# A change to a kernel

A Trainium2 kernel in raw Bass. Each change is traced through the code before it is run; then its result is given, and at the end why.

## The inputs

From the reference program:

~~~python
kernel_name = 'mk_seq_postln_d2_jaxref_r8_3ea232'
~~~

The reference program's inputs, by name, type and shape:

~~~text
L0_attn_x: float32 [4, 512, 256]
L0_attn_wq: float32 [256, 256]
L0_attn_wk: float32 [256, 64]
L0_attn_wv: float32 [256, 64]
L0_attn_wo: float32 [256, 256]
L0_attn_sink: float32 [1, 16, 1, 1]
L0_ffn_w_gate: int8 [256, 1024]
L0_ffn_w_up: int8 [256, 1024]
L0_ffn_w_down: int8 [1024, 256]
L0_ffn_s_gate: float32 [1024]
L0_ffn_s_up: float32 [1024]
L0_ffn_s_down: float32 [256]
L1_attn_w_qkv: float32 [768, 256]
L1_attn_b_qkv: float32 [768]
L1_attn_w_out: float32 [256, 256]
L1_attn_b_out: float32 [256]
L1_ffn_gate_w: float32 [16, 256]
L1_ffn_w1: bfloat16 [16, 176, 256]
L1_ffn_w2: bfloat16 [16, 256, 176]
L1_ffn_w3: bfloat16 [16, 176, 256]
L1_ffn_sw1: bfloat16 [352, 256]
L1_ffn_sw2: bfloat16 [256, 352]
L1_ffn_sw3: bfloat16 [352, 256]
~~~

## The kernel

This version passes the check below. Parts that the changes do not touch are left out, as marked.

~~~python
import numpy as np
import concourse.bass as bass
from concourse import mybir
from contextlib import ExitStack
F32, F32R, BF16 = mybir.dt.float32, mybir.dt.float32r, mybir.dt.bfloat16
I8, I32, U32 = mybir.dt.int8, mybir.dt.int32, mybir.dt.uint32
ALU = mybir.AluOpType
ACT = mybir.ActivationFunctionType
AX = mybir.AxisListType
P = 128
B, T, C = 4, 512, 256
NT, KC = T // P, C // P
H, HD = 16, 16
KVH0 = 4
HALF_WINDOW = 64
NG, GH = 4, 4
NQKV = (C + 2 * KVH0 * HD, 3 * C)
QKH = (H + KVH0, 2 * H)
INTER = 1024
NI = INTER // P
E, I = 16, 176
SHARED = 2
NE = E + SHARED
IH = I // 2
TOK = B * T
CX = C + 2
TT = B * NT
NS = (2 * TOK + E * (P - 1)) // P
EPS = 1e-5
SCALE = HD ** -0.5
MASKED = -1e30
STACK = 64
SHIFT = 3 * HD
PAIRS = H // 2
def key_tile_queries(layer, kt):
    if layer == 1:
        return kt * P, T - kt * P
    lo, hi = max(0, kt * P - HALF_WINDOW), min(T, (kt + 1) * P + HALF_WINDOW)
    return lo, hi - lo
def query_tile_keys(layer, t):
    if layer == 1:
        return 0, (t + 1) * P
    return key_tile_queries(0, t)
def unseen(layer, kt):
    if layer == 1:
        return [(kt * P, (kt + 1) * P, 0, 1)]
    q0, n = key_tile_queries(0, kt)
    middle = kt * P + HALF_WINDOW
    return [(q0, middle, q0 + HALF_WINDOW - kt * P, 1), (middle, q0 + n, 0, -1)]
PARTS = ([[(0, 0), (1, 192)], [(2, 0), (3, 256)]],
         [[(0, 0)], [(1, 0), (3, 384)], [(2, 0)]])
PART_COLS = tuple([sum(key_tile_queries(l, kt)[1] for kt, _ in part) for part in PARTS[l]] for l in (0, 1))
PROB_BUFS = 3
IDLE_HEAD, IDLE_STACK, IDLE_TAIL, IDLE_FFN = 6, 6, 4, 4
IDLE_LOAD, IDLE_IN_HEAD, IDLE_IN_STACK = 8, 2, 4
PV_LAG = 6
SHIFT_AT = 2
MAX_HEADS = tuple([min(GH, 512 // query_tile_keys(l, t)[1]) for t in range(NT)] for l in (0, 1))
MAX_ITEMS = tuple([(t, j) for t in range(NT) for j in range(GH // MAX_HEADS[l][t])] for l in (0, 1))
SUM_BANKS = ((0, 1, 2, 3), (4, 5, 2, 3), (0, 1, 5, 0))
K_BANK = (4, 6)
class Signal:
    def __init__(self, sem, per, primed=0, before=0):
        self.sem, self.per, self.primed, self.before = sem, per, primed, before
    def at(self, turn, n):
        return self.sem, turn * self.per + (n + self.before + self.primed)
PEELED = 7
STEPS = 8
STEP_TURNS = (NS - PEELED) // STEPS
def run_steps(eng, step):
    assert PEELED + STEPS * STEP_TURNS == NS
    def straight(q):
        step(q, q % 4, lambda stage: 0 <= q - stage < NS, lambda stage: (q - stage) // 4)
    for q in range(PEELED):
        straight(q)
    for m in range(STEP_TURNS):
        for i in range(PEELED, PEELED + STEPS):
            step(m * STEPS + i, i % 4, lambda stage: True, lambda stage: m * (STEPS // 4) + (i - stage) // 4)
    for q in range(NS, NS + 3):
        straight(q)
def rotary_tables():
    half = HD // 2
    inv = (np.float32(1.0) / np.float32(10000.0) ** (np.arange(half, dtype=np.float32) / np.float32(half))).astype(np.float32)
    f = np.arange(T, dtype=np.float32)[:, None] * inv[None, :]
    c, s = np.cos(f).astype(np.float32), np.sin(f).astype(np.float32)
    cos = np.stack([c, c], -1).reshape(T, HD)
    sin = np.stack([-s, s], -1).reshape(T, HD)
    return np.ascontiguousarray(np.concatenate([cos, sin], 1))
def build(nc, x, wqkv0, wo0, sink, w_gate, w_up, w_down, s_gate, s_up, s_down,
          wqkv1, b_qkv, wo1, b_out, gate_w, w13, w2, rotary, out):
    ctx = ExitStack()
    scope = [ctx]
    def sb(name, shape, dt=F32):
        return scope[-1].enter_context(nc.sbuf_tensor(name, shape, dt))
    def signal(name, per, primed=0):
        return Signal(ctx.enter_context(nc.semaphore(name)), per, primed)
    def staged(name, *raises):
        sem = ctx.enter_context(nc.semaphore(name))
        return [Signal(sem, sum(raises), 0, sum(raises[:i])) for i in range(len(raises))]
    xs_dram = nc.dram_tensor("slot_x", (NS * P, CX), F32, kind="Internal").ap()
    ys_dram = nc.dram_tensor("token_y", (2 * TOK + 2 * NS * P, C), F32, kind="Internal").ap()
    with ctx:
        ps = ctx.enter_context(nc.psum_tensor("ps", [P, 8, 512], F32))
        ident = sb("ident", [P, P])
        ident_r = sb("ident_r", [P, P], F32R)
        ident_b = sb("ident_b", [P, P], BF16)
# ... lines 107 to 234 left out
        HEAD_SLOT = NG + 2 - HEAD_STEPS // N1
# ... lines 236 to 244 left out
        SPLITS = ("o0", "x1", "x2", "o1")
# ... lines 246 to 248 left out
        qkv, roped, st_hi, st_lo, v_put = (staged(n, k, k) for n, k in (
            ("qkv", NT), ("roped", NT), ("st_hi", 2 * NT), ("st_lo", 2 * NT), ("v_put", NT)))
# ... lines 251 to 261 left out
        proj = staged("proj", NT, NT)
        var_done, rstd_done = (staged(n, NT, NT, NT) for n in ("var", "rstd"))
# ... lines 264 to 269 left out
        dve_step = signal("dve_step", DVE_STEPS)
# ... lines 271 to 295 left out
        def _(sp):
# ... lines 297 to 301 left out
            def batch(b, last):
                for l in (0, 1):
# ... lines 304 to 308 left out
                    if l == 0 and not last:
# ... lines 310 to 343 left out
        def _(pool):
# ... lines 345 to 439 left out
            def batch(b, last):
                def rstd_of(i):
                    for t in range(NT):
                        pool.wait_ge(*var_done[i].at(b, t + 1))
# ... lines 444 to 451 left out
                for l in (0, 1):
                    if l == 1 and last:
# ... lines 454 to 458 left out
                    for g in range(NG):
                        for p, part in enumerate(PARTS[l]):
# ... lines 461 to 471 left out
                            if l == 1 and g + 2 >= HEAD_SLOT and not last:
                                head_step(b + 1, (g + 2 - HEAD_SLOT) * N1 + p)
                    if l == 1 and last:
# ... lines 475 to 513 left out
        def _(act):
# ... lines 515 to 517 left out
            act.dma_start(sg_sb[:], s_gate).then_inc(consts_in.sem, 16)
            act.dma_start(su_sb[:], s_up).then_inc(consts_in.sem, 16)
            act.dma_start(sd_sb[:], s_down.partition_broadcast(P)).then_inc(consts_in.sem, 16)
            act.dma_start(gw_raw[:], gate_w.rearrange("(k p) e -> p k e", p=P)).then_inc(gw_in.sem, 16)
            def load_table(i, func):
                act.activation(table_out[:, i:i + 1], table_in[:], func)
            act.wait_ge(start_dve.sem, 1)
            load_table(3, ACT.Exp)
            for row in (0, 32):
                act.dma_start(bias_raw[row:row + 1, 0:3 * C], b_qkv.unsqueeze(0)).then_inc(bias_in.sem, 16)
                act.dma_start(bias_raw[row:row + 1, 3 * C:4 * C], b_out.unsqueeze(0)).then_inc(bias_in.sem, 16)
            act.wait_ge(w_in[0].sem, 16)
            act.activation(wqkv_s[0][:, 0, :, :], w_raw[0][:], ACT.Copy).then_inc(w_hi.sem, 1)
            def split_hi(b, n, t, bank0=6):
                act.wait_ge(*tr[n].at(b, t + 1))
                act.activation(xT[:, 0, :, t * P:(t + 1) * P],
                               ps[:, bank0 + t % 2, 0:C].rearrange("p (k q) -> p k q", k=KC),
                               ACT.Copy).then_inc(hi[n].sem, 1)
            def logits_out(turn):
                act.wait_ge(*logits.at(turn, 1))
                act.activation(logit_all[:, turn * NT:(turn + 1) * NT, :], ps[:, 0, 0:NT * E].rearrange("p (t e) -> p t e", e=E), ACT.Copy).then_inc(logit_kept.sem, 1)
            def head_step(b, k):
                if k < NT:
                    split_hi(b, "x0", k, bank0=0)
                if 1 <= k <= NT:
                    act.wait_ge(*qkv[0].at(b, k))
                    act.activation(qkv_tile(0, k - 1), ps[:, 2, 0:NQKV[0]], ACT.Copy).then_inc(qkv_out.sem, 1)
            def stack(b, l, t):
                act.wait_ge(*roped[l].at(b, t + 1))
                if t >= 1:
                    act.wait_ge(*q_tr[l].at(b, t))
                q = rot_tile(l, t)[:, 0:C].rearrange("p (h d) -> p h d", d=HD)
                act.activation(q_st[l][:, :, 0:2 * HD].rearrange("p h (r d) -> p h r d", r=2),
                               q.unsqueeze(2).to_broadcast([P, H, 2, HD]), ACT.Copy).then_inc(st_hi[l].sem, 1)
                if t >= 1:
                    act.wait_ge(*k_tr[l].at(b, t))
                nk = QKH[l] - H
                k = rot_tile(l, t)[:, C:C + nk * HD].rearrange("p (h d) -> p h d", d=HD)
                if l == 1:
                    kd = k_st[:, :, 0:4 * HD].rearrange("p h (r d) -> p h r d", r=2)[:, :, :, 0:HD]
                    act.activation(kd, k.unsqueeze(2).to_broadcast([P, H, 2, HD]), ACT.Copy).then_inc(st_hi[l].sem, 1)
                else:
                    kk = k_st[:, 0:2 * KVH0, :].rearrange("p (h r) s -> p h r s", r=2)
# ... lines 561 to 568 stand in the diff
                               ACT.Copy).then_inc(q_out[l].sem, 1)
                n_blk = (KVH0, PAIRS)[l]
                act.wait_ge(*k_tr[l].at(b, t + 1))
                act.activation(kT[STACK:P, 1:2 * n_blk:2, t * P:(t + 1) * P],
                               ps[STACK:P, K_BANK[l]:K_BANK[l] + 2, :].rearrange("p a (n q) -> p (a n) q", q=P)[:, 0:n_blk, :],
                               ACT.Copy).then_inc(k_odd[l].sem, 1)
            def batch(b, last):
                def norm(i, t):
                    act.wait_ge(*rstd_done[i].at(b, t + 1))
                    act.activation(x_all[:, b * NT + t, 0:C], x_all[:, b * NT + t, 0:C], ACT.Identity, bias=shift[:, t:t + 1],
                                   scale=rstd[:, t:t + 1]).then_inc(normed[i].sem, 1)
                def norm_split(i, n):
                    norm(i, 0)
                    for t in range(1, NT):
                        norm(i, t)
                        split_hi(b, n, t - 1)
                    split_hi(b, n, NT - 1)
                def attention(l):
                    n_parts = len(PARTS[l])
                    if l == 1:
                        if b == 0:
                            act.wait_ge(made.sem, MADE)
                        norm_split(1, "x2")
                        for t in range(NT):
                            act.wait_ge(*qkv[1].at(b, t + 1))
# ... lines 594 to 599 stand in the diff
                        if g >= 2:
                            act.wait_ge(*sh_row[g - 2][l].at(b, 2 * 16))
                        act.activation(shift_row[:, g % 2, :], ps[0:GH, 7, :], ACT.Copy).then_inc(sh_out[l].sem, 1)
                    def oT_copy(g):
                        act.wait_ge(*pv[l].at(b, (g + 1) * n_parts))
                        if g >= 1:
                            act.wait_ge(*o_tr[l].at(b, g))
                        act.activation(oT[:], ps[:, 6, :], ACT.Copy).then_inc(oT_out[l].sem, 1)
                    for s in range(NG + 2):
                        if l == 0 and b == 0 and s == 2:
                            act.wait_ge(w_lo.sem, 4)
                            act.wait_ge(bias_split.sem, 4)
                        if s == 1:
                            shift_out(0)
                        if l == 0 and s < 2 and b >= 1:
                            for t in (2 * s, 2 * s + 1):
                                split_hi(b - 1, "x3", t, bank0=4)
                        if l == 0 and s == NG + 1 and b >= 1:
                            logits_out(b - 1)
                        g = s - 2
                        if g < 0:
                            continue
                        for p in range(n_parts):
                            n = PART_COLS[l][p]
                            part = g * n_parts + p
                            if part >= PROB_BUFS:
                                act.wait_ge(*pv[l].at(b, part - PROB_BUFS + 1))
                            for j in range(GH):
                                i = part * GH + j
                                act.wait_ge(*scored[l].at(b, i + 1))
                                act.activation(prob[:, part % PROB_BUFS, j, 0:n], ps[:, 3 + i % 3, 0:n], ACT.Exp,
                                               scale=SCALE).then_inc(exped[l].sem, 1)
                                if p == 0 and j == SHIFT_AT - 1 and s <= NG:
                                    shift_out(s - 1)
                                if p == 1 and j == 1 and g >= 1:
                                    oT_copy(g - 1)
                            if l == 1 and s >= HEAD_SLOT and not last:
# ... lines 637 to 645 stand in the diff
                    act.wait_ge(*gated.at(b, m + 1))
                    if m >= 2:
                        act.wait_ge(*fused.at(b, m - 1))
                    act.activation(gate_sb[:, m % 2, :], ps[:, m % 2, :], ACT.Silu,
                                   scale=sg_sb[:, m:m + 1]).then_inc(silued.sem, 1)
                    if m >= 1:
                        act.wait_ge(*fused.at(b, m))
                        act.activation(fT[:, 0, m - 1, :], fuse_sb[:, (m - 1) % 2, :], ACT.Copy).then_inc(f_hi.sem, 1)
                act.wait_ge(*fused.at(b, NI))
# ... lines 655 to 664 stand in the diff
                head_step(0, k)
            act.wait_ge(made.sem, MADE_EARLY)
# ... lines 667 to 672 stand in the diff
            batch(B - 1, True)
            for t in range(NT):
                split_hi(B - 1, "x3", t, bank0=4)
            logits_out(B - 1)
            act.wait_ge(*logit_kept.at(B - 1, 1))
            act.activation(score[:], logit_all[:], ACT.Exp, scale=-1.0).then_inc(exp_l.sem, 1)
            load_table(2, ACT.Silu)
            def shared_in_hi(t):
                act.wait_ge(xg_tr.sem, t + 1)
                act.activation(xgT[:, 0, :, t % 4 * P:(t % 4 + 1) * P],
                               ps[:, (2, 7)[t % 2], 0:C].rearrange("p (k q) -> p k q", k=KC), ACT.Copy).then_inc(xg_hi.sem, 1)
            shared_in_hi(0)
            shared_in_hi(1)
            for u in range(U + 1):
                if u % 2 == 0 and u // 2 + 2 < TT:
                    shared_in_hi(u // 2 + 2)
                if u < U:
                    act.wait_ge(sh_up.sem, u + 1)
                    act.activation(act_a[:, u % 2, :], ps[:, u % 2, 0:I], ACT.Silu).then_inc(sh_silu.sem, 1)
                if u >= 1:
                    act.wait_ge(sh_htr.sem, u)
                    act.activation(hT[:, (u - 1) % 2, 0, :, :],
                                   ps[0:IH, 3 + (u - 1) % 2, 0:2 * P].rearrange("p (k q) -> p k q", k=2),
                                   ACT.Copy).then_inc(sh_hhi.sem, 1)
                if u < U:
                    if u == 0:
                        act.wait_ge(slotted.sem, 1)
                    act.activation(diag_w[:, u // 2, u % 2, :], ident[:], ACT.Copy,
                                   scale=topw_all[:, u // 2, u % 2:u % 2 + 1]).then_inc(diag_put.sem, 1)
            def scalar_step(q, r, on, before):
                if on(0):
                    act.wait_ge(xs_tr.sem, q + 1)
                    act.activation(xsT[:, r % 2, 0, :, :], ps[:, 3 + r % 2, 0:C].rearrange("p (k n) -> p k n", k=KC),
                                   ACT.Copy).then_inc(xs_hi.sem, 1)
                if on(1):
                    act.wait_ge(e_up.sem, q)
                    act.activation(act_a[:, (r - 1) % 2, :], ps[:, (r - 1) % 2, 0:I], ACT.Silu).then_inc(e_silu.sem, 1)
                if on(2):
                    act.wait_ge(e_htr.sem, q - 1)
                    act.activation(hT[:, (r - 2) % 2, 0, :, :], ps[0:IH, 5 + (r - 2) % 2, 0:2 * P].rearrange("p (k n) -> p k n", k=2),
                                   ACT.Copy).then_inc(e_hhi.sem, 1)
            run_steps(act, scalar_step)
            y_rows = ys_dram[0:2 * TOK, :].rearrange("(t p k) c -> p t k c", p=P, k=2)
# ... lines 716 to 725 left out
        def _(dve):
# ... lines 727 to 736 left out
            def split_lo(b, n, t, bank0=6):
                dve.wait_ge(*hi[n].at(b, t + 1))
                dve.tensor_tensor(out=xT[:, 1, :, t * P:(t + 1) * P],
                                  in0=ps[:, bank0 + t % 2, 0:C].rearrange("p (k q) -> p k q", k=KC),
                                  in1=xT[:, 0, :, t * P:(t + 1) * P].bitcast(F32),
                                  op=ALU.subtract).then_inc(lo[n].sem, 1)
# ... lines 743 to 772 left out
            def stack(b, l, t):
                nk = QKH[l] - H
                dve.wait_ge(*roped[l].at(b, t + 1))
                dve.wait_ge(*st_hi[l].at(b, 2 * t + 1))
                q = rot_tile(l, t)[:, 0:C].rearrange("p (h d) -> p h d", d=HD)
                dve.tensor_tensor(out=q_st[l][:, :, 2 * HD:3 * HD], in0=q, in1=q_st[l][:, :, 0:HD].bitcast(F32),
                                  op=ALU.subtract).then_inc(st_lo[l].sem, 1)
                dve.wait_ge(*st_hi[l].at(b, 2 * t + 2))
                k = rot_tile(l, t)[:, C:C + nk * HD].rearrange("p (h d) -> p h d", d=HD)
                if l == 1:
                    dve.tensor_tensor(out=k_st[:, :, HD:2 * HD], in0=k, in1=k_st[:, :, 0:HD].bitcast(F32),
                                      op=ALU.subtract).then_inc(st_lo[l].sem, 1)
                else:
                    kk = k_st[:, 0:2 * KVH0, :].rearrange("p (h r) s -> p h r s", r=2)
                    dve.tensor_tensor(out=kk[:, :, :, HD:2 * HD], in0=k.unsqueeze(2).to_broadcast([P, KVH0, 2, HD]),
                                      in1=kk[:, :, :, 0:HD].bitcast(F32), op=ALU.subtract).then_inc(st_lo[l].sem, 1)
                if t >= 1:
                    k_copy(b, l, t - 1)
            def k_copy(b, l, t):
                n_blk = (KVH0, PAIRS)[l]
                dve.wait_ge(*k_tr[l].at(b, t + 1))
                dve.tensor_copy(kT[0:STACK, 0:2 * n_blk:2, t * P:(t + 1) * P],
                                ps[0:STACK, K_BANK[l]:K_BANK[l] + 2, :].rearrange("p a (n q) -> p (a n) q", q=P)[:, 0:n_blk, :]
                                ).then_inc(k_even[l].sem, 1)
            def head_step(b, k):
                if k < NT:
                    split_lo(b, "x0", k, bank0=0)
                if k >= 2:
                    rope(b, 0, k - 2)
            def batch(b, last):
                steps = [0]
                def then(ins, carrier=False):
                    steps[0] += 1
                    ins.then_inc(dve_step.sem, 1)
                    dve.wait_ge(*dve_step.at(b, steps[0]))
                    if carrier:
                        dve.memset(carry[:, 0:1], 0.0)
                def norm(i, ready, scale):
                    for t in range(NT):
                        dve.wait_ge(*ready.at(b, t + 1))
                        y = ps[:, SUM_BANKS[i][t], 0:C]
                        if scale is not None:
                            then(dve.tensor_tensor(out=y_tmp[:, t % 2, :], in0=y, in1=scale, op=ALU.mult))
                            y = y_tmp[:, t % 2, :]
                        then(dve.tensor_tensor(out=x_tile(b, t), in0=y, in1=x_tile(b, t), op=ALU.add))
                        then(dve.bn_stats(out=stats[:, t, :], in_=x_tile(b, t)), carrier=True)
# ... lines 819 to 831 stand in the diff
                        rope(b, 1, 0)
                        for t in range(NT):
                            if t + 1 < NT:
                                rope(b, 1, t + 1)
                            stack(b, 1, t)
                        k_copy(b, 1, NT - 1)
                    def normalise(g):
                        dve.wait_ge(*o_tr[l].at(b, g + 1))
                        o4 = ps[:, 7, :].rearrange("p (t h d) -> p t h d", t=NT, d=32)
                        dve.reciprocal(rden[:], o4[:, :, :, HD]).then_inc(rden_done[l].sem, 1)
                        dve.wait_ge(*rden_done[l].at(b, g + 1))
                        dve.tensor_tensor(
                            out=o_sb[:, :, g * GH * HD:(g + 1) * GH * HD].rearrange("p t (h d) -> p t h d", d=HD),
                            in0=o4[:, :, :, 0:HD], in1=rden[:].unsqueeze(3).to_broadcast([P, NT, GH, HD]),
                            op=ALU.mult).then_inc(o_put[l].sem, 1)
                    for s in range(NG + 2):
                        if s < NG:
                            for i, (t, j) in enumerate(MAX_ITEMS[l]):
                                n = query_tile_keys(l, t)[1]
                                mh = MAX_HEADS[l][t]
                                k = s * n_items + i
                                dve.wait_ge(*raw_score[l].at(b, k + 1))
                                dve.tensor_reduce(out=negmax[:, t, s * GH + j * mh:s * GH + (j + 1) * mh],
                                                  in_=ps[:, k % 3, 0:mh * n].rearrange("p (h n) -> p h n", n=n),
                                                  axis=AX.X, op=ALU.max, negate=True).then_inc(maxed[l].sem, 1)
                        if l == 0 and s < 2 and b >= 1:
                            for t in (2 * s, 2 * s + 1):
                                split_lo(b - 1, "x3", t, bank0=4)
                        ahead = l == 1 and s >= HEAD_SLOT and not last
                        if ahead:
                            head_step(b + 1, (s - HEAD_SLOT) * N1)
                        if s >= 3:
                            normalise(s - 3)
# ... lines 865 to 872 stand in the diff
                for m in range(NI):
                    dve.wait_ge(*silued.at(b, m + 1))
                    dve.wait_ge(*upped.at(b, m + 1))
                    if m >= 2:
                        dve.wait_ge(*f_lo.at(b, m - 1))
                    dve.scalar_tensor_tensor(out=fuse_sb[:, m % 2, :], in0=ps[:, 2 + m % 2, :], scalar=su_sb[:, m:m + 1],
                                             in1=gate_sb[:, m % 2, :], op0=ALU.mult, op1=ALU.mult).then_inc(fused.sem, 1)
                norm(1, down, sd_sb[:])
                if b == 0:
                    dve.wait_ge(made.sem, MADE)
                attention(1)
                norm(2, proj[1], None)
                assert steps[0] == DVE_STEPS, steps[0]
            for k in range(HEAD_STEPS):
                head_step(0, k)
            dve.wait_ge(made.sem, MADE_EARLY)
            dve.wait_ge(start_dve.sem, 2)
            for t in range(NT):
                stack(0, 0, t)
            k_copy(0, 0, NT - 1)
            for b in range(B - 1):
                batch(b, False)
            batch(B - 1, True)
            for t in range(NT):
                split_lo(B - 1, "x3", t, bank0=4)
            n_place = [0]
            def after(ins):
                n_place[0] += 1
                ins.then_inc(place.sem, 1)
                dve.wait_ge(place.sem, n_place[0])
            dve.wait_ge(exp_l.sem, 1)
            after(dve.tensor_scalar(out=score[:], in0=score[:], scalar1=1.0, scalar2=None, op0=ALU.add))
            after(dve.reciprocal(score[:], score[:]))
            for t in range(TT):
                ins = dve.max(out=top8[:, t, :], in_=score[:, t, :])
            after(ins)
            for t in range(TT):
                ins = dve.max_index(out=idx8[:, t, :], in_max=top8[:, t, :], in_values=score[:, t, :])
            after(ins)
            dve.tensor_tensor(out=tsum[:], in0=top8[:, :, 0], in1=top8[:, :, 1], op=ALU.add)
            after(dve.tensor_copy(idxf[:], idx8[:, :, 0:2]))
            dve.reciprocal(tsum[:], tsum[:])
            for s in (0, 1):
# ... lines 916 to 1006 left out
        def _(pe):
# ... lines 1008 to 1010 left out
            def keep_clock(bank, n):
                for _ in range(n):
                    pe.matmul(ps[:, bank, :], ident_b[:], idle_b[:], start=True, stop=True)
# ... lines 1014 to 1046 left out
            def stack_tr(b, l, t):
                n_blk = (KVH0, PAIRS)[l]
                pe.wait_ge(*st_lo[l].at(b, 2 * t + 1))
                if t >= 1:
                    pe.wait_ge(*q_out[l].at(b, t))
                elif l == 0:
                    pe.wait_ge(*qkv_out.at(b, NT))
                for n in range(PAIRS):
                    ins = pe.matmul(ps[:, 2 + n // 4, (n % 4) * P:(n % 4 + 1) * P],
                                    q_st[l][:, 2 * n:2 * n + 2, :].rearrange("p h s -> p (h s)"), ident_r[:],
                                    start=True, stop=True)
                ins.then_inc(q_tr[l].sem, 1)
                pe.wait_ge(*st_lo[l].at(b, 2 * t + 2))
                if t >= 1:
                    pe.wait_ge(*k_even[l].at(b, t))
                    pe.wait_ge(*k_odd[l].at(b, t))
                for n in range(n_blk):
                    ins = pe.matmul(ps[:, K_BANK[l] + n // 4, (n % 4) * P:(n % 4 + 1) * P],
                                    k_st[:, 2 * n:2 * n + 2, :].rearrange("p h s -> p (h s)"), ident_r[:],
                                    start=True, stop=True)
                ins.then_inc(k_tr[l].sem, 1)
            def batch(b, last):
                def attention(l):
                    n_parts, n_items = len(PARTS[l]), len(MAX_ITEMS[l])
                    if l == 1:
                        split_tr(b, "x2", x_all[:, b * NT:(b + 1) * NT, :], normed[1].at(b, NT - 1), NT - 2)
                        for t in range(NT):
# ... lines 1074 to 1082 left out
                            if t == 2:
                                pe.wait_ge(*lo["x2"].at(b, NT))
                                stack_tr(b, 1, 0)
                        for t in range(1, NT):
                            stack_tr(b, 1, t)
                            if t < NT - 1:
                                pe.wait_ge(*roped[1].at(b, NT - 1))
                                keep_clock(0, IDLE_STACK)
                        keep_clock(0, IDLE_HEAD)
# ... lines 1092 to 1100 left out
                        mh = MAX_HEADS[l][t]
                        dst = ps[:, bank, 0:mh * n].rearrange("p (h n) -> p h n", n=n)
                        if l == 0:
                            m0 = k0 - (t * P - HALF_WINDOW)
                            pe.matmul(dst, ident_b[:], band[:, m0:m0 + n].unsqueeze(1).to_broadcast([P, mh, n]),
                                      start=True, stop=False, skip_group_check=True)
                        else:
                            pe.matmul(dst[:, :, n - P:n], ident_b[:], causal_q[:].unsqueeze(1).to_broadcast([P, mh, P]),
                                      start=True, stop=False, skip_group_check=True)
                        for jj in range(mh):
                            h = g * GH + j * mh + jj
                            ins = pe.matmul(dst[:, jj, :], qT[:, h // 2, t * P:(t + 1) * P], kT[:, k_block(h), k0:k0 + n],
                                            start=False, stop=True, skip_group_check=True)
                        ins.then_inc(raw_score[l].sem, 1)
                    def score_item(g, i):
                        p, j = i // GH, i % GH
                        h = g * GH + j
                        item = g * n_parts * GH + i
                        if item >= 3:
                            pe.wait_ge(*exped[l].at(b, item - 2))
                        for kt, col in PARTS[l][p]:
                            q0, n = key_tile_queries(l, kt)
                            ins = pe.matmul(ps[:, 3 + item % 3, col:col + n],
                                            kT[:, k_block(h), kt * P:(kt + 1) * P], qT[:, h // 2, q0:q0 + n], start=True, stop=True,
                                            skip_group_check=True)
                        ins.then_inc(scored[l].sem, 1)
                    def pv_part(g, p):
                        pe.wait_ge(*kept[l].at(b, g * n_parts + p + 1))
                        if p == 0 and g >= 1:
                            pe.wait_ge(*oT_out[l].at(b, g))
                        for i, (kt, off) in enumerate(PARTS[l][p]):
                            q0, n = key_tile_queries(l, kt)
                            for j in range(GH):
                                h = g * GH + j
                                ins = pe.matmul(ps[32 * j:32 * j + 32, 6, q0:q0 + n],
                                                v_aug[l][:, kt, h // 4 if l == 0 else h, :],
                                                prob[:, (g * n_parts + p) % PROB_BUFS, j, off:off + n], start=(p == 0 and i == 0),
                                                stop=(p == n_parts - 1 and i == len(PARTS[l][p]) - 1), skip_group_check=True)
                        ins.then_inc(pv[l].sem, 1)
                    def o_transposes(g):
                        pe.wait_ge(*oT_out[l].at(b, g + 1))
                        if g >= 1:
                            pe.wait_ge(*o_put[l].at(b, g))
                        for t in range(NT):
                            ins = pe.transpose(ps[:, 7, t * P:(t + 1) * P], oT[:, t * P:(t + 1) * P], ident[:])
                        ins.then_inc(o_tr[l].sem, 1)
                    pe.wait_ge(*q_out[l].at(b, NT))
                    pe.wait_ge(*k_even[l].at(b, NT))
                    pe.wait_ge(*k_odd[l].at(b, NT))
                    pe.wait_ge(*v_put[l].at(b, NT))
                    def shift_tr(s):
                        pe.wait_ge(*maxed[l].at(b, s * n_items))
                        if s >= 2:
                            pe.wait_ge(*sh_out[l].at(b, s - 1))
                        if s >= 4:
                            pe.wait_ge(*o_put[l].at(b, s - 3))
                        for t in range(NT):
                            ins = pe.matmul(ps[0:GH, 7, t * P:(t + 1) * P], negmax[:, t, (s - 1) * GH:s * GH], ident_r[:],
                                            start=True, stop=True)
                        ins.then_inc(sh_tr[l].sem, 1)
                    for s in range(NG + 2):
                        g = s - 2
                        if l == 0 and s == 2 and b >= 1:
                            pe.wait_ge(*lo["x3"].at(b - 1, NT))
                        if g >= 0:
                            pe.wait_ge(*sh_row[g][l].at(b, 2 * 16))
                        for i in range(max(n_items, n_parts * GH)):
                            if g >= 0 and i < n_parts * GH:
                                score_item(g, i)
                            if s < NG and i < n_items:
                                raw_item(s, i)
                            if i == SHIFT_AT and 1 <= s <= NG:
                                shift_tr(s)
                            if l == 0 and s == NG and i == n_items - 1 and b >= 1:
                                router(b - 1)
                            if l == 1 and s >= HEAD_SLOT and i % GH == GH - 1 and i // GH < n_parts and not last:
                                head_step(b + 1, (s - HEAD_SLOT) * N1 + i // GH)
                            item = g * n_parts * GH + i - PV_LAG
                            if g >= 0 and i < n_parts * GH and item >= 0 and item % GH == GH - 1:
                                pv_part(*divmod(item // GH, n_parts))
                            if g >= 1 and i == GH + 3:
                                if s <= NG:
                                    pe.wait_ge(*sh_out[l].at(b, s))
                                o_transposes(g - 1)
                        if l == 0 and s < 2 and b >= 1:
                            if s == 0:
                                pe.wait_ge(*normed[2].at(b - 1, NT))
                            for t in (2 * s, 2 * s + 1):
# ... lines 1189 to 1194 stand in the diff
                        pe.wait_ge(w_lo.sem, 4)
                        pe.wait_ge(gw_split.sem, 2)
                        pe.wait_ge(bias_split.sem, 4)
# ... lines 1198 to 1204 stand in the diff
                        bank = SUM_BANKS[2 * l][t]
# ... lines 1206 to 1218 stand in the diff
                    split_tr(b, "x1", x_all[:, b * NT:(b + 1) * NT, :], normed[0].at(b, t + 1), t)
                pe.wait_ge(w_int8.sem, 48)
                keep_clock(0, IDLE_FFN)
                pe.wait_ge(*lo["x1"].at(b, NT))
                for m in range(NI):
                    for w, bank0, sig, free in ((wg_sb, 0, gated, silued), (wu_sb, 2, upped, fused)):
                        if m >= 2:
                            pe.wait_ge(*free.at(b, m - 1))
                        for part in (0, 1):
                            for k in range(KC):
                                ins = pe.matmul(ps[:, bank0 + m % 2, :], w[:, k, m * P:(m + 1) * P], xT[:, part, k, :],
                                                start=(part + k == 0), stop=(part == 1 and k == KC - 1))
                        ins.then_inc(sig.sem, 1)
                for t in range(NT):
                    for m in range(NI):
                        if t == 0:
                            pe.wait_ge(*f_lo.at(b, m + 1))
                        for part in (0, 1):
                            ins = pe.matmul(ps[:, SUM_BANKS[1][t], 0:C], fT[:, part, m, t * P:(t + 1) * P], wd_sb[:, m, :],
                                            start=(m + part == 0), stop=(m == NI - 1 and part == 1))
                    ins.then_inc(down.sem, 1)
                    if t >= 2:
                        split_tr(b, "x2", x_all[:, b * NT:(b + 1) * NT, :], normed[1].at(b, t - 1), t - 2)
                attention(1)
            keep_clock(7, IDLE_LOAD)
            for k in range(HEAD_STEPS):
                if k == 1:
                    pe.wait_ge(w_lo.sem, 1)
                head_step(0, k)
                keep_clock(7, IDLE_IN_HEAD)
            pe.wait_ge(made.sem, MADE_EARLY)
            for t in range(NT):
                stack_tr(0, 0, t)
                keep_clock(7, IDLE_IN_STACK)
            for b in range(B - 1):
                batch(b, False)
            batch(B - 1, True)
            pe.wait_ge(*normed[2].at(B - 1, NT))
            for t in range(NT):
                x3_tr(B - 1, t)
            pe.wait_ge(*lo["x3"].at(B - 1, NT))
            router(B - 1)
            def sh_input(t):
# ... lines 1262 to 1410 left out
~~~

## The check

Each version is built for the chip and then run in the instruction-level simulator with its race detector on. The run must end, and the outputs must be finite and agree with the reference within bounds. A version can fail by a data race, a semaphore race, a deadlock, NaN or inf, wrong values, a read of memory that it has not written, or a refusal by the build. The simulator fills memory that was never written with NaN and refuses most reads of bytes that still belong to an earlier tile. The race detector takes semaphore waits and drains, with what follows from them, as order. Queue order serves between TensorE's matmuls and transposes, except in the row-tile case below; on another engine it does not order a compute instruction's write after an earlier compute instruction's read, whatever the distance. It also counts as data races, when nothing orders them, two engines on one PSUM bank and 32-partition quadrant, reads included; two matmuls from different row tiles of one tiling mode into one bank and quadrant; and two Pool instructions in which different Q7 cores both read or both write the same 16 partitions, the cores being counted from each operand's start partition. A wait on an engine's compute instruction covers its earlier compute instructions. Most reads of SBUF or PSUM bytes last written under another tensor's name are refused, padding included.

## Change 1, to the kernel above

~~~diff
--- before.py
+++ after.py
@@ -561,8 +561,6 @@
                     kb = k.unsqueeze(2).to_broadcast([P, KVH0, 2, HD])
                     act.activation(kk[:, :, :, 0:HD], kb, ACT.Copy)
                     act.activation(kk[:, :, :, 2 * HD:3 * HD], kb, ACT.Copy).then_inc(st_hi[l].sem, 1)
-                if t >= 1:
-                    stack_out(b, l, t - 1)
             def stack_out(b, l, t):
                 act.wait_ge(*q_tr[l].at(b, t + 1))
                 act.activation(qT[:, :, t * P:(t + 1) * P], ps[:, 2:4, :].rearrange("p a (n q) -> p (a n) q", q=P),
@@ -594,6 +592,8 @@
                             act.activation(v_aug[1][:, t, :, 0:HD], ps[:, (1, 5)[t % 2], 0:C].rearrange("p (h d) -> p h d", d=HD),
                                            ACT.Copy).then_inc(v_put[1].sem, 1)
                             stack(b, 1, t)
+                            if t >= 1:
+                                stack_out(b, 1, t - 1)
                         stack_out(b, 1, NT - 1)
                     def shift_out(g):
                         act.wait_ge(*sh_tr[l].at(b, g + 1))
@@ -637,9 +637,23 @@
                                 head_step(b + 1, (s - HEAD_SLOT) * N1 + p)
                     if l == 0:
                         load_table(0, ACT.Silu)
+                    ahead = l == 1 and not last
+                    if ahead:
+                        stack(b + 1, 0, 0)
                     oT_copy(NG - 1)
-                    for t in range(NT):
+                    if ahead:
+                        stack_out(b + 1, 0, 0)
+                        stack(b + 1, 0, 1)
+                    for t in (0, 1):
                         split_hi(b, ("o0", "o1")[l], t)
+                    if ahead:
+                        stack_out(b + 1, 0, 1)
+                    for t in (2, 3):
+                        split_hi(b, ("o0", "o1")[l], t)
+                    if ahead:
+                        for t in (2, 3):
+                            stack(b + 1, 0, t)
+                            stack_out(b + 1, 0, t)
                 attention(0)
                 norm_split(0, "x1")
                 for m in range(NI):
@@ -655,10 +669,6 @@
                 act.activation(fT[:, 0, NI - 1, :], fuse_sb[:, (NI - 1) % 2, :], ACT.Copy).then_inc(f_hi.sem, 1)
                 load_table(1, ACT.Exp)
                 attention(1)
-                if not last:
-                    for t in range(NT):
-                        stack(b + 1, 0, t)
-                    stack_out(b + 1, 0, NT - 1)
                 for t in range(NT):
                     norm(2, t)
             for k in range(HEAD_STEPS):
@@ -667,6 +677,8 @@
             act.wait_ge(start_dve.sem, 2)
             for t in range(NT):
                 stack(0, 0, t)
+                if t >= 1:
+                    stack_out(0, 0, t - 1)
             stack_out(0, 0, NT - 1)
             for b in range(B - 1):
                 batch(b, False)
@@ -819,13 +831,13 @@
                         dve.bn_aggr(out=mv[:, t, :], in_=stats[:, t, :]).then_inc(var_done[i].sem, 1)
                         if i < 2 and t >= 2:
                             split_lo(b, ("x1", "x2")[i], t - 2)
-                        if i == 2 and not last:
-                            stack(b + 1, 0, t)
+                        if i == 2 and not last and t < 2:
+                            stack(b + 1, 0, t + 2)
+                        if i == 2 and not last and t == 2:
+                            k_copy(b + 1, 0, NT - 1)
                     if i < 2:
                         for t in (NT - 2, NT - 1):
                             split_lo(b, ("x1", "x2")[i], t)
-                    if i == 2 and not last:
-                        k_copy(b + 1, 0, NT - 1)
                 def attention(l):
                     n_parts, n_items = len(PARTS[l]), len(MAX_ITEMS[l])
                     if l == 1:
@@ -865,8 +877,15 @@
                         if ahead:
                             for p in range(1, N1):
                                 head_step(b + 1, (s - HEAD_SLOT) * N1 + p)
+                    ahead = l == 1 and not last
+                    if ahead:
+                        stack(b + 1, 0, 0)
                     normalise(NG - 1)
-                    for t in range(NT):
+                    for t in (0, 1):
+                        split_lo(b, ("o0", "o1")[l], t)
+                    if ahead:
+                        stack(b + 1, 0, 1)
+                    for t in (2, 3):
                         split_lo(b, ("o0", "o1")[l], t)
                 attention(0)
                 norm(0, proj[0], None)
@@ -1189,6 +1208,9 @@
                                 x3_tr(b - 1, t)
                     for part in range(NG * n_parts - (PV_LAG + GH - 1) // GH, NG * n_parts):
                         pv_part(*divmod(part, n_parts))
+                    ahead = l == 1 and not last
+                    if ahead:
+                        stack_tr(b + 1, 0, 0)
                     o_transposes(NG - 1)
                     name = ("o0", "o1")[l]
                     if l == 0 and b == 0:
@@ -1198,7 +1220,11 @@
                         pe.wait_ge(made.sem, MADE)
                     for t in range(NT):
                         split_tr(b, name, o_sb, o_put[l].at(b, NG), t)
+                        if ahead and t == 1:
+                            stack_tr(b + 1, 0, 1)
                     for t in range(NT):
+                        if ahead and t >= 2:
+                            stack_tr(b + 1, 0, t)
                         pe.wait_ge(*lo[name].at(b, t + 1))
                         if l == 0 and t == 0 and b >= 1:
                             pe.wait_ge(*logit_kept.at(b - 1, 1))
@@ -1206,13 +1232,9 @@
                         if bank in SUM_BANKS[2 * l][:t]:
                             pe.wait_ge(*var_done[2 * l].at(b, SUM_BANKS[2 * l].index(bank) + 1))
                         product(ps[:, bank, 0:C], t, wo_s[l], 0, C, (None, bout_r)[l]).then_inc(proj[l].sem, 1)
-                        if l == 1 and t >= 1 and not last:
-                            stack_tr(b + 1, 0, t - 1)
                         if l == 0 and t >= 2:
                             split_tr(b, "x1", x_all[:, b * NT:(b + 1) * NT, :], normed[0].at(b, t - 1), t - 2)
-                    if l == 1 and not last:
-                        keep_clock(6, IDLE_TAIL)
-                        stack_tr(b + 1, 0, NT - 1)
+                    if ahead:
                         keep_clock(6, IDLE_TAIL)
                 attention(0)
                 for t in (NT - 2, NT - 1):
~~~

### Trace

1. The hunks, in order.
   - ACT `stack`: the trailing `stack_out(b, l, t - 1)` goes.
   - ACT layer-1 prologue: `stack_out(b, 1, t - 1)` now follows each `stack`.
   - ACT end of attention: with `ahead`, the next batch's `stack`/`stack_out` (q_st[0], k_st, qT, odd kT, banks 2, 3, 4) are interleaved with `oT_copy(NG - 1)` and `split_hi`.
   - ACT batch: the old loop after `attention(1)` goes.
   - ACT startup: explicit `stack_out`.
   - DVE `norm(2)`: stacks 2 and 3 follow t=0 and t=1, and `k_copy(b + 1, 0, NT - 1)` moves from after the loop to after t=2.
   - DVE end of attention: stack 0 before `normalise(3)`, stack 1 between the `split_lo` pairs.
   - PE: `stack_tr(b+1, 0, 0)` before `o_transposes(3)`, 1 after `split_tr` 1, and 2 and 3 before products 2 and 3; one `keep_clock(6, IDLE_TAIL)` goes.

2. ACT `stack` refactor. At startup and in layer 1 the old sequence was stack(t), then stack_out(t-1). The new loops issue the same calls in the same order, and the final `stack_out(…, NT - 1)` stays. No wait is lost.

3. Does the early `stack(b+1, 0, 0)` overwrite k_st or q_st[0] while PE still reads them? The last k_st reader is `stack_tr(b, 1, 3)`. ACT has passed `act.wait_ge(*k_tr[l].at(b, t + 1))` in `stack_out(b, 1, 3)`. The last q_st[0] reader was likewise covered by the layer-0 `stack_out(b, 0, 3)`. DVE writes the low parts only after `st_hi`. Ordered.

4. Does `stack_tr(b+1, 0, 0)` hit banks 2, 3 or 4 while they are being read?
   - Banks 3 and 4 held scores read by Exp. PE waits `st_lo`(1), DVE had waited `st_hi`(1), and ACT raises that after every Exp of the layer. A wait covers earlier ACT instructions.
   - Bank 2 held raw scores: `shift_tr(4)` waited `maxed` = 4·n_items, which is all of them.
   - Bank 2 also held the next qkv: `pe.wait_ge(*qkv_out.at(b, NT))` covers that copy.
   - K transposes for layer 0 are 4 blocks of 128 columns, which is bank 4 alone. Product 2 in bank 5 is apart.

5. qT and kT: `stack_out` and `k_copy` overwrite them after `q_tr`/`k_tr`, which PE raises after the last layer-1 score. The shift-row DMAs into the scoring path were waited by PE through `sh_row[g][l]` before those scores. No overlap.

6. Deadlock, t by t.
   - t=0: ACT stack 0 needs only `roped`; DVE stack 0 follows; PE `stack_tr` 0 follows. ACT oT_copy(3) feeds `o_transposes(3)`, then normalise(3), then `split_tr` 0 and 1.
   - t=1: ACT stack 1 needs q_tr 1 and k_tr 1, both issued. ACT splits 0 and 1, DVE `split_lo` 0 and 1, DVE stack 1 (with `k_copy` 0), then PE `stack_tr` 1. ACT `stack_out` 1 follows. `split_tr` 2 and 3 precede split_hi 2 and 3.
   - t=2: products 0 and 1 are issued before `stack_tr` 2. DVE norm t=0 needs proj 1, then stack 2 raises st_lo 5 and 6 and copies k 1, so `stack_tr` 2 proceeds.
   - t=3: DVE norm t=1 needs proj 2, then stack 3. `stack_tr` 3 proceeds. DVE norm t=2 needs proj 3, from product 2 issued before `stack_tr` 3. `k_copy` 3 needs k_tr 4. Product 3 follows `stack_tr` 3, with `var_done[2]` 1 already raised.
   No cycle.

7. Removed ordering. Formerly `k_copy(b + 1, 0, NT - 1)` came after the whole `norm(2)` loop, so k_even 4 also meant that all DVE reads of `SUM_BANKS[2]` = (0, 1, 5, 0) were done. Now it comes after t=2. Does anything else order the t=3 read of bank 0 before PE's next write there?
   - The read: `y = ps[:, SUM_BANKS[i][t], 0:C]` with i=2, t=3 is bank 0, taken by the add into `x_tile(b, 3)` after proj[1] reaches 4.
   - The next write: attention(0) of batch b+1, s=0, i=0. `raw_item(0, 0)` writes bank k % 3 = 0, as DVE's reader `ps[:, k % 3, …]` shows. All 128 partitions are written, starting with the ident_b × band matmul.

8. PE waits between product 3 and that write, for b+1=1. After `keep_clock(6, IDLE_TAIL)`:
   - `q_out[0].at(1, 4)` and `k_odd[0].at(1, 4)`: ACT `stack_out` 3, which precedes ACT's `norm(2, t)` and depends only on `stack_tr` 3.
   - `k_even[0].at(1, 4)`: DVE `k_copy` 3, issued before norm t=3.
   - `v_put[0].at(1, 4)`: the next batch's V from the head steps, independent of proj 4.
   - At s=0, g is -2, so no `sh_row`, no score, no shift.
   - `pe.wait_ge(*normed[2].at(b - 1, NT))` would cover the read, but stands after the s=0 item loop.
   - `var_done[2]` is waited only to 1, for t=0's earlier use of bank 0.

9. Could the left-out head of `raw_item` close it? Those lines are not printed; a ring wait on `maxed` for older items of this layer would not apply to item 0, which has none. Every printed wait leaves the read unordered. PE queue order puts the write after product 3, but orders nothing on DVE.

10. Banks 1 and 5: the reads of t=1 and t=2 precede `k_copy` 3 on DVE, so k_even 4 covers them. Only the t=3 read of bank 0 is exposed. The Trainium skill's PSUM page says that two engines on one bank and quadrant at once collide, and that guarding must be by bank × quadrant. Here the same bytes are also overwritten.

11. `keep_clock(6, IDLE_TAIL)`: banks 6 and 7 were read by split_hi/lo, and PE has waited `lo["o1"]` to 4. DVE's step count is unchanged because `stack` and `k_copy` do not use `then`.

12. Weighing. The stack pipeline itself is ordered and does not deadlock. Moving stack 3 and the last k_copy ahead of norm t=3 removes the printed order between DVE's read of bank 0 and the next batch's first raw-score matmul. The detector needs no particular timing for this, and it occurs at the first batch boundary. The forecast is a data race on PSUM bank 0.

Verdict before the run: it fails with a data race (chance of passing: 7 in 100).

### Result

The version failed with a data race.

~~~text
PsumBankConflict: PSUM bank conflict (core 0): PE WRITE(ps) and the earlier DVE READ(ps) both use PSUM bank 0, partitions 0-31, and nothing orders them: the earlier instruction is DVE instruction #256 and engine PE is only synchronized with DVE instructions through #255.
Prior Instruction I-4236 : DVE TensorTensor wait:S[proj]>=8 out=[dt.float32@x_all_set+774:[[4128, 128], [1, 256]]] in=[dt.float32@ps_set:[[4096, 128], [1, 256]], dt.float32@x_all_set+774:[[4128, 128], [1, 256]]] op=AluOpType.add  update:S[dve_step]++1
Current Instruction I-7893 :  PE Matmult wait:S[v_put]>=12 out=[dt.float32@ps_set:[[4096, 128], [1, 384]]] in=[dt.bfloat16@band_set+64:[[256, 128], [0, 2], [1, 192]], dt.bfloat16@ident_b_set:[[128, 128], [1, 128]]] start_tensor_calc=True stop_tensor_calc=False tile_size=(128, 128) tile_position=(0, 0) 
~~~

## Trying a fix

Steps 7 and 8 found it: DVE instruction #256, waiting `proj` >= 8, is batch 0's t=3 add from bank 0; the band matmul waiting `v_put` >= 12 is batch 1's first raw score. PE reaches only #255. PE needs `var_done[2].at(b, NT)` first.

~~~diff
--- before.py
+++ after.py
@@ -1237,4 +1237,5 @@
                     if ahead:
                         keep_clock(6, IDLE_TAIL)
+                        pe.wait_ge(*var_done[2].at(b, NT))
                 attention(0)
                 for t in (NT - 2, NT - 1):
~~~

The t=3 `var_done[2]` increment follows the bank 0 add on DVE, so the wait covers that read and leaves the early `k_copy` in place. Product 3 and `stack_tr` 3 are issued before it, so DVE can reach it: no cycle. Later `var_done` increments need later PE products, so they follow the wait. Banks 1 and 5 were already covered. What remains is a fault in a left-out line, hidden so far. Chance of passing: 88 in 100.

The patched version passed the check.

The pass confirms that this wait orders the bank 0 read and that, with it, the moved stacks neither deadlock nor race in the simulator; the patched version was not run on a chip. The patch cures the fault. `var_done` comes after `bn_stats` and `bn_aggr`, so PE waits slightly past the read. Given up is any overlap of batch b+1's first raw scores with that t=3 work. The wait would also serve under `l == 0` with `b >= 1`, before the first `raw_item`, but there it must be `var_done[2].at(b - 1, NT)`: the batch has moved on by one, and the count for `b` would never come.

## Why change 1 failed

The rule comes from the check: two engines on one PSUM bank and quadrant need an order, and queue order on PE gives none over DVE's reads. Before the change, `k_copy(b + 1, 0, NT - 1)` stood after the whole `norm(2)` loop, so PE's `pe.wait_ge(*k_even[l].at(b, NT))` covered the t=3 read as an earlier instruction of DVE.

The fault could show on a chip (not run): the PSUM page reports `PSUM_COLLISION` and wrong data, and the matmul could overwrite sums not yet read.

The trace in hindsight. The forecast of a data race was right. Steps 7 and 8 decided it, and they hold.

Step 9 left open the unprinted head of `raw_item`; the failing run settles that nothing there orders the read. Step 8's account of the layer-0 V writer and step 5's of the shift-row DMAs rest on left-out lines. For the former, the message shows the matmul waiting on `v_put` and still unordered.

The freedom from deadlock in step 6 was not settled by the failing run, which stopped at the race. The patched version ran to the end, with one more PE wait after those steps.

To carry over. When an instruction that raises a semaphore is moved earlier on its engine, list the reads and writes it now precedes, in PSUM and in SBUF, and check that the next conflicting access on another engine is still ordered after each of them. In PSUM, any two accesses by different engines to one bank and quadrant conflict, reads included.
